# Layer 1 rank-one sums ("M" sums) regrouped: one head and one query half per group, spread over all eight groups, with new step counts on PE, ScalarE and VectorE

A Trainium2 kernel in raw Bass, reviewed for correctness before it was run.

## The reference

~~~python
import numpy as np
import jax
import jax.numpy as jnp
def _softmax(x, axis=-1):
    return jax.nn.softmax(x, axis=axis)
def _gelu(x):
    return jax.nn.gelu(x, approximate=True)
def _silu(x):
    return jax.nn.silu(x)
def _sigmoid(x):
    return jax.nn.sigmoid(x)
def _layernorm(x, axis=-1, eps=1e-5):
    m = jnp.mean(x, axis=axis, keepdims=True)
    v = jnp.var(x, axis=axis, keepdims=True)
    return (x - m) / jnp.sqrt(v + eps)
def _scatter_add(tgt, idx, src, axis=0):
    return tgt.at[idx].add(src)
def _segment_sum(src, seg, n):
    return jax.ops.segment_sum(src, seg, n)
kernel_name = 'mk_adj_resnorm_d2_adj_256_128d64'
def setup_inputs(seed: int = 0):
    np.random.seed(seed)
    _w = jnp.asarray
    def _rec_inputs():
        import jax
        import jax.numpy as jnp
        _gk = jax.random.key(seed)
        x = -0.0005207 + 1.001 * jax.random.normal(jax.random.fold_in(_gk, 1), (8, 2048, 256), jnp.float32)
        _a = jax.random.bernoulli(jax.random.fold_in(_gk, 2), 0.015625, (2048, 2048))
        adj = _a.astype(jnp.int32)
        return x, adj
    x, adj = _rec_inputs()
    def _L0_gnn_setup():
        import jax, jax.numpy as jnp
        import numpy as np
        import math
        CHUNK = 256
        NUM_HEADS = 4
        EPS = 1e-05
        key = jax.random.key(seed)
        ks = jax.random.split(key, 12)
        B, N, F = (4, 2048, 256)
        x = jax.random.normal(ks[0], (B, N, F), dtype=jnp.float32)
        adj_matrix = jax.random.randint(ks[1], (N, N), 0, 2, dtype=jnp.int32)
        s = 1.0 / math.sqrt(F)
        Wq = jax.random.normal(ks[2], (F, F), dtype=jnp.float32) * s
        bq = jnp.zeros((F,), dtype=jnp.float32)
        Wk = jax.random.normal(ks[3], (F, F), dtype=jnp.float32) * s
        bk = jnp.zeros((F,), dtype=jnp.float32)
        Wv = jax.random.normal(ks[4], (F, F), dtype=jnp.float32) * s
        bv = jnp.zeros((F,), dtype=jnp.float32)
        Wo = jax.random.normal(ks[5], (F, F), dtype=jnp.float32) * s
        bo = jnp.zeros((F,), dtype=jnp.float32)
        gamma = jnp.ones((F,), dtype=jnp.float32)
        beta = jnp.zeros((F,), dtype=jnp.float32)
        return {'x': x, 'adj_matrix': adj_matrix, 'Wq': Wq, 'bq': bq, 'Wk': Wk, 'bk': bk, 'Wv': Wv, 'bv': bv, 'Wo': Wo, 'bo': bo, 'gamma': gamma, 'beta': beta}
    _L0_gnn_all = _L0_gnn_setup()
    _L0_gnn_in = {k: v for k, v in _L0_gnn_all.items() if k in ('Wq', 'bq', 'Wk', 'bk', 'Wv', 'bv', 'Wo', 'bo', 'gamma', 'beta', )}
    del _L0_gnn_all
    def _L1_gnn_setup():
        import jax, jax.numpy as jnp
        import numpy as np
        B, N, IN_F = (8, 1024, 256)
        N_H, D_F = (4, 64)
        NEG_SLOPE = 0.2
        key = jax.random.key(seed)
        k1, k2, k3, k4 = jax.random.split(key, 4)
        h = jax.random.normal(k1, (B, N, IN_F), dtype=jnp.float32)
        adj = jax.random.randint(k2, (N, N), 0, 2, dtype=jnp.int32)
        W = jax.random.normal(k3, (IN_F, N_H * D_F), dtype=jnp.float32) * IN_F ** (-0.5)
        a = jax.random.normal(k4, (N_H, 2 * D_F), dtype=jnp.float32) * D_F ** (-0.5)
        return {'h': h, 'adj': adj, 'W': W, 'a': a}
    _L1_gnn_all = _L1_gnn_setup()
    _L1_gnn_in = {k: v for k, v in _L1_gnn_all.items() if k in ('W', 'a', )}
    del _L1_gnn_all
    return {
        "x": x,
        "adj": adj,
        "L0_gnn_Wq": _L0_gnn_in["Wq"],
        "L0_gnn_bq": _L0_gnn_in["bq"],
        "L0_gnn_Wk": _L0_gnn_in["Wk"],
        "L0_gnn_bk": _L0_gnn_in["bk"],
        "L0_gnn_Wv": _L0_gnn_in["Wv"],
        "L0_gnn_bv": _L0_gnn_in["bv"],
        "L0_gnn_Wo": _L0_gnn_in["Wo"],
        "L0_gnn_bo": _L0_gnn_in["bo"],
        "L0_gnn_gamma": _L0_gnn_in["gamma"],
        "L0_gnn_beta": _L0_gnn_in["beta"],
        "L1_gnn_W": _L1_gnn_in["W"],
        "L1_gnn_a": _L1_gnn_in["a"],
    }
def reference(x, adj, L0_gnn_Wq, L0_gnn_bq, L0_gnn_Wk, L0_gnn_bk, L0_gnn_Wv, L0_gnn_bv, L0_gnn_Wo, L0_gnn_bo, L0_gnn_gamma, L0_gnn_beta, L1_gnn_W, L1_gnn_a):
    import jax
    import jax.numpy as jnp
    def _L0_gnn_ref(x, adj_matrix, Wq, bq, Wk, bk, Wv, bv, Wo, bo, gamma, beta):
        import jax, jax.numpy as jnp
        import numpy as np
        import math
        CHUNK = 256
        NUM_HEADS = 4
        EPS = 1e-05
        B, N, Fin = x.shape
        H = NUM_HEADS
        Dout = Wq.shape[0]
        Dh = Dout // H
        Nc = N // CHUNK
        q = (x @ Wq.T + bq).reshape(B, N, H, Dh).transpose(0, 2, 1, 3)
        k = (x @ Wk.T + bk).reshape(B, N, H, Dh).transpose(0, 2, 1, 3)
        v = (x @ Wv.T + bv).reshape(B, N, H, Dh).transpose(0, 2, 1, 3)
        kc = k.reshape(B, H, Nc, CHUNK, Dh)
        vc = v.reshape(B, H, Nc, CHUNK, Dh)
        scores = jnp.einsum('bhnd,bhjcd->bhnjc', q, kc) / jnp.sqrt(jnp.asarray(Dh, dtype=q.dtype))
        scores = jnp.clip(scores, -10.0, 10.0)
        mask = adj_matrix.reshape(N, Nc, CHUNK)[None, None]
        scores = jnp.where(mask == 0, jnp.asarray(-10.0, scores.dtype), scores)
        attn = jax.nn.softmax(scores, axis=-1)
        ctx = jnp.einsum('bhnjc,bhjcd->bhnd', attn, vc)
        ctx = ctx.transpose(0, 2, 1, 3).reshape(B, N, Dout)
        out = ctx @ Wo.T + bo
        out = out + x
        mu = jnp.mean(out, axis=-1, keepdims=True)
        var = jnp.mean(jnp.square(out - mu), axis=-1, keepdims=True)
        out = (out - mu) * jax.lax.rsqrt(var + EPS) * gamma + beta
        return out
    def _L1_gnn_ref(h, adj, W, a):
        import jax, jax.numpy as jnp
        import numpy as np
        B, N, IN_F = (8, 1024, 256)
        N_H, D_F = (4, 64)
        NEG_SLOPE = 0.2
        Wh = (h @ W).reshape(h.shape[0], h.shape[1], N_H, D_F)
        a_src, a_dst = (a[:, :D_F], a[:, D_F:])
        s_src = jnp.einsum('bnhd,hd->bnh', Wh, a_src)
        s_dst = jnp.einsum('bnhd,hd->bnh', Wh, a_dst)
        e = s_src[:, :, None, :] + s_dst[:, None, :, :]
        e = jnp.where(e > 0, e, NEG_SLOPE * e)
        mask = (adj != 0)[None, :, :, None]
        e = jnp.where(mask, e, -jnp.inf)
        alpha = jax.nn.softmax(e, axis=2)
        alpha = jnp.nan_to_num(alpha, nan=0.0)
        h_out = jnp.einsum('bijh,bjhd->bihd', alpha, Wh)
        h_out = h_out.reshape(h.shape[0], h.shape[1], N_H * D_F)
        return jax.nn.elu(h_out)
    x = _layernorm(x + _L0_gnn_ref(x, adj, L0_gnn_Wq, L0_gnn_bq, L0_gnn_Wk, L0_gnn_bk, L0_gnn_Wv, L0_gnn_bv, L0_gnn_Wo, L0_gnn_bo, L0_gnn_gamma, L0_gnn_beta), axis=-1)
    x = _layernorm(x + _L1_gnn_ref(x, adj, L1_gnn_W, L1_gnn_a), axis=-1)
    return x
_drawn_inputs = setup_inputs
def setup_inputs(seed=0):
    import zlib
    import numpy as np
    out = dict(_drawn_inputs(seed))
    spreads = {'L0_gnn_bq': (0.0, 0.269),
     'L0_gnn_bk': (0.0, 2.0),
     'L0_gnn_bv': (0.0, 0.1),
     'L0_gnn_bo': (0.0, 0.1),
     'L0_gnn_gamma': (1.0, 0.2),
     'L0_gnn_beta': (0.0, 0.1)}
    factors = {}
    for name, (base, spread) in spreads.items():
        noise = np.random.default_rng([zlib.crc32(name.encode()), seed]).standard_normal(out[name].shape)
        drawn = base * np.exp(spread * noise) if base else spread * noise
        out[name] = jnp.asarray(drawn.astype(out[name].dtype))
    for name, factor in factors.items():
        out[name] = (out[name] * factor).astype(out[name].dtype)
    return out
~~~

## The kernel before

This version passed the check below.

Parts that the change does not touch are left out, as marked.

~~~python
from contextlib import ExitStack
import concourse.bass as bass
from concourse import mybir
ALU = mybir.AluOpType
ACT = mybir.ActivationFunctionType
AX = mybir.AxisListType
F32 = mybir.dt.float32
F16 = mybir.dt.float16
BF16 = mybir.dt.bfloat16
I32 = mybir.dt.int32
I8 = mybir.dt.int8
P = 128
B, N, F = 8, 2048, 256
H, D = 4, 64
CHUNK = 256
NC = N // CHUNK
NT = N // P
NG = N // 512
FT = F // P
DV = D + 1
CLIP = 80.0
EPS = 1e-5
SHIFT0 = 5.84
SHIFT = 8.3177661667
DX = 2 * DV
HALF = N // 2
CTX_LAG, DEN_LAG, ADD_LAG = 3, 4, 5
UNITS0 = H * NG
UNITS1 = 2 * H * NT
TURNS = ((2, 3, 0, 1), (0, 1, 2, 3), (0, 1, 2, 3))
PREP_BANKS = (0, 1, 2, 6)
STACKED = 16 * 2 * 2 * 2
MF = NT // 2 * (1 + H)
SLOTS = 3
GROUPS1 = 2 * H
def build(nc, x, adj, Wq, bq, Wk, bk, Wv, bv, Wo, bo, gamma, beta, W1, a1, out):
    with ExitStack() as ctx:
        def sb(name, shape, dt):
            return ctx.enter_context(nc.sbuf_tensor(name, shape, dt))
        def sem(name):
            return ctx.enter_context(nc.semaphore(name))
        clip_hi = sb("clip_hi", [P, NT, N], I8)
        edge = sb("edge", [P, NT * N], I8)
        x_keep = sb("x_keep", [P, NT, F], F32)
        reg_t = sb("reg_t", [P, 4096], F32)
        reg_c = sb("reg_c", [P, 4096], F32)
        reg_q = sb("reg_q", [P, NC * H * 2 * DX], F32)
        reg_k = sb("reg_k", [P, 4096], F32)
        v1 = sb("v1", [P, NC * H * 2 * DV], F32)
        w_t = sb("w_t", [P, 4, FT, F], F32)
        w1 = sb("w1", [P, FT, F], F32)
        wa = sb("wa", [P, FT, 2, H], F32)
        nz = sb("nz", [P, 2, N], BF16)
        b_qk = sb("b_qk", [P, 3, FT], F32)
        gamma_all = sb("gamma_all", [P, F], F32)
        beta_all = sb("beta_all", [P, F], F32)
        bias_row = sb("bias_row", [1, F], F32)
        ident = sb("ident", [P, P], F32)
        ident_b = sb("ident_b", [P, P], BF16)
        ones = sb("ones", [4, P], F32)
# ... lines 61 to 82 left out
        probs0_lo = nz[:, :, :].rearrange("p u n -> p (u n)").bitcast(F16).rearrange(
            "p (u j n) -> p u j n", u=4, j=2)
        edge_b = nz[:, :, :].rearrange("p u (j n) -> p u j n", j=NT)
        elu_e = nz[:, :, :].rearrange("p u n -> p (u n)").bitcast(F32).rearrange("p (u t f) -> p u t f", u=2, f=F)
        c_t = reg_k[0:H * NT, 2 * HALF:2 * HALF + P]
        g_bufs = reg_t[:, 2048:4096].bitcast(BF16).rearrange("p (u n) -> p u n", u=4)
        ctxs = reg_c[:, :].rearrange("p (t f) -> p t f", f=F)
# ... lines 90 to 92 left out
        bo_row = reg_c[0:1, 3584:4096].rearrange("p (k f) -> p k f", k=2)
        gat_s = scaled[:, :, :, :].rearrange("p u t d -> p (u t d)")[:, 0:NT // 2 * DV].rearrange(
            "p (t d) -> p t d", d=DV)
        prods = reg_c[:, 0:3 * 2 * H * DX].rearrange("p (u g d) -> p u g d", u=3, d=DX)
        wa_prod = reg_c[:, 2560:2560 + FT * 2 * H * D].rearrange("p (t s h d) -> p t s h d", t=FT, s=2, h=H)
        q16 = reg_q[:, 0:8192].bitcast(F16).rearrange("p (k h n) -> p k h n", k=2, h=H)
        w_hi = reg_q[:, 0:NC * H * DX].bitcast(BF16)
        w_lo = reg_q[:, NC * H * DX:2 * NC * H * DX].bitcast(F16)
        k16 = reg_k[:, :].bitcast(F16)
        k16_v = k16.rearrange("p (c h n) -> p c h n", c=NC, h=H)
        c_all = reg_k[:, 0:2 * HALF].rearrange("p (u n) -> p u n", u=2)
        adj_rows = reg_k[:, :].bitcast(I32).rearrange("p (u n) -> p u n", u=2)
        v_hi = v1[:, 0:NC * H * DV].bitcast(BF16)
        v_lo = v1[:, NC * H * DV:NC * H * DV + NC * H * D].bitcast(F16)
        v_hi_v = v_hi.rearrange("p (c h t d) -> p c h t d", c=NC, h=H, t=2)
        v_lo_v = v_lo.rearrange("p (c h t d) -> p c h t d", c=NC, h=H, t=2)
        v1_v = v1[:, :].rearrange("p (c h t d) -> p c h t d", c=NC, h=H, t=2)
        m_sum = v1[:, :].rearrange("p (t h d) -> p t h d", t=NT, h=H)
        ps = ctx.enter_context(nc.psum_tensor("ps", [P, 8, 512], F32))
        c_dram = nc.dram_tensor("c_scratch", (B, H, N), F32, kind="Internal").ap()
# ... lines 113 to 183 left out
        def _(sp):
# ... lines 185 to 190 left out
            def keep_x(b):
                sp.dma_start(x_keep[:, :, :],
                             x[bass.ds(b, 1), :, :].rearrange("o (t p) f -> p (o t) f", p=P)).then_inc(s_xk, 16)
            def stack(b, p):
                for t in range(2):
                    tok, chunks = slice(t * HALF, t * HALF + HALF), slice(t * NC // 2, (t + 1) * NC // 2)
                    sp.wait_ge(s_lo, b * 16 + 8 * p + 4 * (t + 1))
                    for e in range(2):
                        h, rows = 2 * p + e, slice(D * e, D * e + D)
                        for k in range(2):
                            half = slice(D * k, D * k + D)
                            sp.dma_start(q16[half, :, h, tok], parts[rows, 0:2, tok]).then_inc(s_stack[p][t], 16)
                            sp.dma_start(k16_v[half, chunks, h, :], parts[rows, 2 + k, tok].rearrange(
                                "p (c n) -> p c n", n=CHUNK)).then_inc(s_stack[p][t], 16)
# ... lines 205 to 258 left out
        def _(pool):
# ... lines 260 to 294 left out
            with pool.Fori(0, B) as b:
                pool.wait_ge(s_c1, b * GROUPS1 + 2)
                pool.sem_inc(s_gate_p, 1)
                nc.gpsimd.memset(v_hi_v[:, :, :, :, D:DV].rearrange("p c h t d -> p (c h t) d"),
# ... lines 299 to 317 left out
        def _(pe):
            pe.wait_ge(s_const, 1)
            pe.wait_ge(s_w, 16 * 13)
            for k in range(4):
                for f in range(FT):
# ... lines 323 to 325 left out
                    for t in range(FT):
                        last = nc.tensor.transpose(ps[:, m % 4, t * P:t * P + P],
                                                   w_nat[:, k, t, f * P:f * P + P], ident[:, :])
                    last.then_inc(s_wturn, 1)
            pe.wait_ge(s_wcopy, 4 * FT)
            for f in range(FT):
                last = nc.tensor.matmul(ps[0:1, 4, 0:F], b_qk[:, 2, f:f + 1], w_t[:, 3, f, :],
                                        start=(f == 0), stop=(f == FT - 1))
            last.then_inc(s_bias, 1)
            for t in range(NT):
                pe.wait_ge(s_nz, t + 1)
                for half in range(2):
                    m = 2 * t + half
                    if m >= 4:
                        pe.wait_ge((s_clip_v, s_clip_s)[half], t - 1)
                    bank = ps[:, m % 4, :].bitcast(BF16)
                    for j in range(8):
                        jt = 8 * half + j
                        last = nc.tensor.transpose(bank[:, j * P:j * P + P],
                                                   nz[:, t % 2, jt * P:jt * P + P], ident_b[:, :])
                    last.then_inc(s_adj_t, 1)
            for s in (s_clip_v, s_clip_s):
                pe.wait_ge(s, NT)
            def turn(b, r, groups, src, ready, banks=(0, 1, 2, 3)):
                for g in groups:
                    ready(g)
                    for f in range(FT):
# ... lines 353 to 355 left out
                        for t in range(4):
                            last = nc.tensor.transpose(ps[:, banks[i % 4], t * P:t * P + P],
                                                       src(4 * g + t)[:, f * P:f * P + P], ident[:, :])
                        last.then_inc(s_turn, 1)
            def turned(b, r, n):
                pe.wait_ge(s_turn_c, b * 24 + 8 * r + FT * n)
            def tokens_by_features(m, bank, w, row=None):
                for t in range(2):
                    o = ps[:, bank, t * F:t * F + F]
                    g, tok = m // 2, slice((2 * (m % 2) + t) * P, (2 * (m % 2) + t + 1) * P)
                    for f in range(FT):
                        last = nc.tensor.matmul(o, x_t[:, g, f, tok], w[:, f, :], start=(f == 0),
                                                stop=(f == FT - 1 and row is None))
                    if row is not None:
                        last = nc.tensor.matmul(o, ones[0:1, :], row, start=False, stop=True)
                return last
            def project_qk(b, p):
                for m in range(2 * NG):
# ... lines 374 to 376 left out
                    for f in range(FT):
                        last = nc.tensor.matmul(ps[:, PREP_BANKS[m % 4], :], w_t[:, k, f, p * P:p * P + P],
                                                x_t[:, g, f, :],
                                                start=(f == 0), stop=(f == FT - 1))
                    last.then_inc(s_qk, 1)
            def scores0(b, c, n):
                h, g = n // NG, n % NG
                pe.wait_ge(s_cl, b * (NC * UNITS0) + c * UNITS0 + n + 1)
                for j in range(2):
                    o = ps[:, 2 * (n % 2) + j, :]
                    keys = k16[:, bass.ds(c * (H * CHUNK) + h * CHUNK + j * P, P)]
                    for k in range(2):
                        last = nc.tensor.matmul(o, keys, q16[:, k, h, g * 512:g * 512 + 512],
                                                start=(k == 0), stop=(k == 1))
                last.then_inc(s_s0, 1)
            def context0(b, c, n):
                h = n // NG
                pe.wait_ge(s_lo_v if n % 2 else s_lo_p, b * (NC * UNITS0 // 2) + c * (UNITS0 // 2) + n // 2 + 1)
                pe.wait_ge(s_sc, b * (NC * UNITS0) + c * UNITS0 + n + 1)
                for j in range(2):
                    v = ((v_hi[:, bass.ds(c * (2 * H * DV) + (2 * h + j) * DV, DV)], DV),
                         (v_lo[:, bass.ds(c * (2 * H * D) + (2 * h + j) * D, D)], D))
                    for t in range(4):
                        for i, part in enumerate((probs0_hi, probs0_lo)):
                            for k, (cols, width) in enumerate(v):
                                last = nc.tensor.matmul(
                                    ps[:, 4 + n % 4, t * DV:t * DV + width],
                                    part[:, n % 4, j, t * P:t * P + P], cols,
                                    start=(j == 0 and t == 0 and i == 0 and k == 0), stop=(j == 1 and i == 1),
                                    skip_group_check=True)
                last.then_inc(s_o0, 1)
            def chunk0(b, c, first):
                for n in range(UNITS0):
                    if first and n == 2 * NG:
                        for t in range(2):
                            pe.wait_ge(s_stack[1][t], (b + 1) * STACKED)
                    scores0(b, c, n)
                    if n >= CTX_LAG:
                        context0(b, c, n - CTX_LAG)
                    elif not first:
                        context0(b, c - 1, n - CTX_LAG + UNITS0)
            def sums1(b, g, q, k, first):
                h = g % H
                pe.wait_ge(s_m1, b * UNITS1 + q * 4 + (g * NT + k + 5))
                cols = bass.ds(q * (4 * H * DX) + (k // 2 * 2 * H + 2 * h + k % 2) * DX, DX)
                for t in range(NT // 2):
                    o = ps[:, 3 * (g % 2) + t // SLOTS, t % SLOTS * DX:(t % SLOTS + 1) * DX]
                    for i, part in enumerate((w_hi, w_lo)):
                        last = nc.tensor.matmul(o, g_bufs[:, k, t * P:t * P + P], part[:, cols],
                                                start=(first and i == 0 and t % SLOTS == 0), stop=False,
                                                skip_group_check=True)
                last.then_inc(s_o1, 1)
            def m_step(b, u, q, run):
                step = b * MF + q * 2 + (NT // 2 * run + u)
                cols = slice(0, H) if run == 0 else slice(run - 1, run)
                pe.wait_ge(s_eb, step + 1)
                pe.wait_ge(s_ms, step + 1)
                for j in range(NT):
                    for part in (w_hi, w_lo):
                        y = part.rearrange("p (c h t d) -> p c t h d", c=NC, h=H, t=2)[:, j // 2, j % 2, cols, DV:DX]
                        last = nc.tensor.matmul(ps[:, 6 + u, 0:(cols.stop - cols.start) * DV], edge_b[:, u, j, :], y,
                                                start=(j == 0 and part is w_hi), stop=(j == NT - 1 and part is w_lo))
                last.then_inc(s_mf, 1)
            def quad1(b, g, q, first):
                for k in range(4):
                    sums1(b, g, q, k, first and k == 0)
                    if g <= H and k % 2 == 1:
                        m_step(b, k // 2, q, g)
            def prepare(b):
                pe.wait_ge(s_c1, b * GROUPS1 + 1)
                turn(b, 0, TURNS[0], lambda t: x_in[t // 4][:, t % 4, :],
                     lambda g: pe.wait_ge(s_x[g], 16 * b + 16), PREP_BANKS)
                turned(b, 0, NG)
                for m in range(NC):
                    if m >= 4:
                        pe.wait_ge(s_vc, b * NC + m - 3)
                    tokens_by_features(m, PREP_BANKS[m % 4], w_t[:, 2, :, :]).then_inc(s_v, 1)
                pe.wait_ge(s_vc, b * NC + NC)
                project_qk(b, 0)
                pe.wait_ge(s_lo, b * 16 + 8)
                project_qk(b, 1)
                pe.wait_ge(s_lo, b * 16 + 16)
            def layers(b):
                pe.wait_ge(s_vones, 2 * b + 1)
                for t in range(2):
                    pe.wait_ge(s_stack[0][t], (b + 1) * STACKED)
                chunk0(b, 0, True)
                with pe.Fori(1, NC) as c:
                    chunk0(b, c, False)
                for n in range(UNITS0 - CTX_LAG, UNITS0):
                    context0(b, NC - 1, n)
                turn(b, 1, TURNS[1], lambda t: ctxs[:, t, :],
# ... lines 469 to 476 left out
                for t in range(NT):
                    if t % 4 == 0:
                        turned(b, 2, t // 4 + 1)
                    for f in range(FT):
                        last = nc.tensor.matmul(ps[:, 7, t * 2 * H:(t + 1) * 2 * H],
                                                x_t[:, t // 4, f, t % 4 * P:t % 4 * P + P],
                                                wa[:, f, :, :], start=(f == 0), stop=(f == FT - 1))
                last.then_inc(s_ab, 1)
                for m in range(NC):
                    if m == 1:
                        pe.wait_ge(s_gv, b * 7 + 1)
                        nc.tensor.transpose(ps[0:H, 6, 0:P], gat_max[:, :], ident[:, :]).then_inc(s_ab, 1)
                    if m == 2:
                        pe.wait_ge(s_gv, b * 7 + 3)
                        nc.tensor.matmul(ps[:, 6, 256:256 + H], ones[0:H, :], gat_diag[:, :],
                                         start=True, stop=True).then_inc(s_ab, 1)
                    if m == 3:
                        pe.wait_ge(s_gv, b * 7 + 6)
                        pe.sem_inc(s_gate_t, 1)
                        nc.tensor.transpose(ps[0:H * NT, 6, 384:384 + P],
                                            gat_c[:, :, :].rearrange("p h t -> p (h t)"),
                                            ident[:, :]).then_inc(s_ab, 1)
# ... lines 499 to 501 left out
                pe.wait_ge(s_wl, b * NC + NC)
                for g in range(GROUPS1):
                    pe.wait_ge(s_c1, b * GROUPS1 + g + 1)
                    quad1(b, g, 0, True)
                    with pe.Fori(1, NT // 4) as q:
# ... lines 507 to 513 left out
        def _(act):
            def turn(b, r, groups):
                for g in groups:
                    i = TURNS[r].index(g)
                    for f in range(FT):
                        act.wait_ge(s_turn, b * 24 + 8 * r + FT * i + (FT if r == 0 else f + 1))
                        bank = (PREP_BANKS if r == 0 else range(4))[(FT * i + f) % 4]
                        nc.scalar.activation(x_t[:, g, f, :], ps[:, bank, :], ACT.Copy).then_inc(s_turn_c, 1)
            def high_parts(b, p):
                for m in range(2 * NG):
                    g, k = m // 2, m % 2
                    act.wait_ge(s_qk, b * 16 + 8 * p + m + 1)
                    if p == 1 and m % 4 == 0:
                        act.wait_ge(s_stack[0][m // 4], (b + 1) * STACKED)
                    nc.scalar.activation(parts[:, 2 * k, g * 512:g * 512 + 512], ps[:, PREP_BANKS[m % 4], :], ACT.Identity,
                                         bias=b_qk[:, k, p:p + 1]).then_inc(s_hi, 1)
            def exp0(b, c, n):
                act.wait_ge(s_cl, b * (NC * UNITS0) + c * UNITS0 + n + 3)
                nc.scalar.activation(probs0[:, n % 4, :, :], probs0[:, n % 4, :, :], ACT.Exp,
                                     scale=0.125, bias=consts[:, 2:3]).then_inc(s_e0, 1)
            def scale0(b, c, n, first=False):
                h, g = n // NG, n % NG
                act.wait_ge(s_rd, b * (NC * UNITS0) + c * UNITS0 + n + 1)
                if not first:
                    act.wait_ge(s_add, b * ((NC - 1) * UNITS0) + (c - 1) * UNITS0 + n + 1)
                for t in range(4):
                    dst = ctxs[:, 4 * g + t, h * D:h * D + D] if first else scaled[:, n % 4, t, :]
                    last = nc.scalar.activation(dst, ps[:, 4 + n % 4, t * DV:t * DV + D],
                                                ACT.Copy, scale=rden[:, n % 4, t:t + 1])
                last.then_inc(s_sc, 1)
            def chunk0(b, c, first=False, second=False):
                for n in range(UNITS0):
                    exp0(b, c, n)
                    if first and n == DEN_LAG:
                        for t in range(2):
                            act.wait_ge(s_stack[1][t], (b + 1) * STACKED)
                    if n >= DEN_LAG:
                        scale0(b, c, n - DEN_LAG, first)
                    elif not first:
                        scale0(b, c - 1, n - DEN_LAG + UNITS0, second)
            def edges_b(b, p, u, run):
                act.wait_ge(s_mf, b * MF + p * 2 + (NT // 2 * run + u + 1))
                nc.scalar.activation(edge_b[:, u, :, :],
                                     edge[:, :].rearrange("p (j n) -> p j n", j=NT)[
                                         :, :, bass.ds(p * (2 * P) + (u * P + (HALF if run else 0)), P)],
                                     ACT.Copy).then_inc(s_eb, 1)
            def m_copy(b, p, u, run):
                act.wait_ge(s_mf, b * MF + p * 2 + (NT // 2 * run + u + 3))
                tile, width = H * DV, (DV if run else H * DV)
                to = u * tile + (NT // 2 * tile + (run - 1) * DV if run else 0)
                nc.scalar.activation(v1[:, bass.ds(p * (2 * tile) + to, width)], ps[:, 6 + u, 0:width],
                                     ACT.Copy).then_inc(s_ms, 1)
            def root(b, i, tiles):
                act.wait_ge(s_ag, b * 5 + i)
                nc.scalar.activation(std[:, tiles], mv[:, tiles, 1], ACT.Sqrt, bias=consts[:, 0:1]).then_inc(s_sq, 1)
            def elu_exp(b, g):
                if g >= 2:
                    act.wait_ge(s_y, b * 2 * NG + 2 * (g - 2) + 2)
                nc.scalar.activation(elu_e[:, g % 2, :, :], ctxs[:, 4 * g:4 * g + 4, :],
                                     ACT.Exp).then_inc(s_ee, 1)
            def v_high(b, m):
                act.wait_ge(s_v, b * NC + m + 1)
                nc.scalar.activation(v_hi_v[:, m, :, :, 0:D],
                                     ps[:, PREP_BANKS[m % 4], :].rearrange("p (t h d) -> p h t d", t=2, h=H),
                                     ACT.Copy).then_inc(s_vh, 1)
            def between(b, tail, prepare):
                if prepare:
                    turn(b + 1, 0, TURNS[0])
                if tail:
                    act.wait_ge(s_c1, b * GROUPS1 + GROUPS1 + 2)
                    elu_exp(b, 0)
                for g in range(NG):
                    if tail and g + 1 < NG:
                        elu_exp(b, g + 1)
                    if prepare:
                        v_high(b + 1, 2 * g)
                        v_high(b + 1, 2 * g + 1)
                if prepare:
                    act.wait_ge(s_w, 16 * 13)
                    if tail:
                        act.wait_ge(s_y, (b + 1) * (2 * NG))
                    high_parts(b + 1, 0)
                if tail:
                    root(b, 5, slice(0, NT))
                if prepare:
                    high_parts(b + 1, 1)
            def layers(b):
                chunk0(b, 0, first=True)
                chunk0(b, 1, second=True)
                with act.Fori(2, NC) as c:
                    chunk0(b, c)
                for n in range(UNITS0 - DEN_LAG, UNITS0):
                    scale0(b, NC - 1, n)
                turn(b, 1, TURNS[1])
                for i in range(4):
                    root(b, i + 1, slice(NT // 2 * (i % 2), NT // 2 * (i % 2 + 1)))
                def wh_copy(m):
                    act.wait_ge(s_wh, b * NC + m + 1)
                    nc.scalar.activation(v1_v[:, m, :, :, 0:D],
                                         ps[:, 4 + m % 2, :].rearrange("p (t h d) -> p h t d", t=2, h=H),
                                         ACT.Copy).then_inc(s_whc, 1)
                turn(b, 2, TURNS[2])
                for m in range(3):
                    wh_copy(m)
                act.wait_ge(s_ab, b * 4 + 4)
                nc.scalar.activation(c_t, ps[0:H * NT, 6, 384:384 + P], ACT.Copy).then_inc(s_cr, 1)
                act.wait_ge(s_gv, b * 7 + 6)
                nc.scalar.activation(gat_x[:, :, :, :], gat_nd[:, :, :, :], ACT.Exp, scale=-1.0,
                                     bias=consts[:, 1:2]).then_inc(s_xy, 1)
                nc.scalar.activation(gat_y[:, :, :, :], gat_nd[:, :, :, :], ACT.Exp, scale=-0.2,
                                     bias=consts[:, 1:2]).then_inc(s_xy, 1)
                nc.scalar.activation(gat_c[:, :, :], gat_c[:, :, :], ACT.Exp, scale=-0.8).then_inc(s_xy, 1)
                for m in range(3, NC):
                    wh_copy(m)
                for c in range(NC):
                    act.wait_ge(s_pr, b * 2 * NC + 2 * c + 2)
                    nc.scalar.activation(w_hi[:, c * (2 * H * DX):(c + 1) * (2 * H * DX)],
                                         prods[:, c % 3, :, :].rearrange("p g d -> p (g d)"),
                                         ACT.Copy).then_inc(s_wh_hi, 1)
                act.wait_ge(s_edge, NT)
                for u in range(2):
                    edges_b(b, 0, u, 0)
                for run in range(1 + H):
                    with act.Fori(0, NT // 4 - 1) as p:
                        for u in range(2):
                            m_copy(b, p, u, run)
                            edges_b(b, p + 1, u, run)
                    for u in range(2):
                        m_copy(b, NT // 4 - 1, u, run)
                        if run < H:
                            edges_b(b, 0, u, run + 1)
            act.wait_ge(s_const, 1)
            for t in range(NT):
                act.wait_ge(s_adj_t, 2 * t + 2)
                nc.scalar.activation(clip_hi[:, 8:16, t * P:t * P + P],
                                     ps[:, (2 * t + 1) % 4, :].bitcast(BF16).rearrange("p (j n) -> p j n", j=8),
                                     ACT.Identity, scale=2 * CLIP, bias=consts[:, 3:4]).then_inc(s_clip_s, 1)
            between(-1, False, True)
            with act.Fori(0, B - 1) as b:
                layers(b)
                between(b, True, True)
            layers(B - 1)
            between(B - 1, True, False)
        @block.vector
        def _(dve):
            dve.wait_ge(s_w, 16 * 13)
            for f in range(FT):
                for s in range(2):
                    nc.vector.tensor_tensor(wa_prod[:, f, s, :, :], w1[:, f, :].rearrange("p (h d) -> p h d", h=H),
                                            a_all[:, :, s, :], ALU.mult).then_inc(s_setup, 1)
            nc.vector.tensor_tensor(bias_row[:, :], bo_row[:, 0, :], bo_row[:, 1, :],
                                    ALU.subtract).then_inc(s_setup, 1)
            dve.wait_ge(s_setup, 5)
            for f in range(FT):
                for s in range(2):
# ... lines 669 to 692 left out
            def low_part(b, p, m):
                g, k = m // 2, m % 2
                dve.wait_ge(s_hi, b * 16 + 8 * p + m + 1)
                tok = slice(g * 512, g * 512 + 512)
                nc.vector.scalar_tensor_tensor(out=parts[:, 2 * k + 1, tok], in0=ps[:, PREP_BANKS[m % 4], :],
                                               scalar=b_qk[:, k, p:p + 1], in1=parts[:, 2 * k, tok],
# ... lines 699 to 704 left out
            def clip0(b, c, n):
# ... lines 706 to 709 left out
                nc.vector.scalar_tensor_tensor(out=probs0[:, n % 4, :, :],
                                               in0=ps[:, 2 * (n % 2):2 * (n % 2) + 2, :], scalar=-CLIP,
                                               in1=clip_hi[:, bass.ds(2 * c, 2), g * 512:g * 512 + 512],
                                               op0=ALU.max, op1=ALU.min).then_inc(s_cl, 1)
            def low0(b, c, n):
# ... lines 715 to 717 left out
            def invert0(b, c, n):
                unit = b * (NC * UNITS0) + c * UNITS0 + n
                dve.wait_ge(s_o0, unit + 5)
                dve.wait_ge(s_sc, unit + 1)
                nc.vector.reciprocal(rden[:, n % 4, :], ps[:, 4 + n % 4, D:4 * DV:DV]).then_inc(s_rd, 1)
            def chunk0(b, c, first):
                for n in range(UNITS0):
# ... lines 725 to 727 left out
                    elif not first:
                        invert0(b, c - 1, n - DEN_LAG + UNITS0)
                    if n % 2 == 0 and n >= 1:
                        low0(b, c, n - 1)
                    elif n == 0 and not first:
                        low0(b, c - 1, UNITS0 - 1)
            def stats_of(t, src):
# ... lines 735 to 739 left out
                    last = nc.vector.bn_aggr(mv[:, t, :], stats[:, t, :])
                last.then_inc(s_ag, 1)
            def inverse_root(b, i, tiles):
                dve.wait_ge(s_sq, b * 5 + i)
                nc.vector.reciprocal(rstd[:, tiles], std[:, tiles]).then_inc(s_rs, 1)
                dve.wait_ge(s_rs, b * 5 + i)
            def normalise(t, dst, src):
                return nc.vector.tensor_scalar(dst[:, t, :], src[:, t, :], mv[:, t, 0:1], rstd[:, t:t + 1],
                                               ALU.subtract, ALU.mult)
            def mask1(b, g, q, k):
                half, h = divmod(g, H)
                dve.wait_ge(s_o1, b * UNITS1 + q * 4 + (g * NT + k + 1))
                nd = gat_nd[:, :, :, :].rearrange("p c h t -> p (c h t)")
                nc.vector.scalar_tensor_tensor(out=g_bufs[:, k, :],
                                               in0=c_all[:, g % 2, :],
                                               scalar=nd[:, bass.ds(q * (4 * H) + (k // 2 * 2 * H + 2 * h + k % 2), 1)],
                                               in1=edge[:, bass.ds(q * (4 * N) + (k * N + half * HALF), HALF)],
                                               op0=ALU.is_gt, op1=ALU.mult).then_inc(s_m1, 1)
            def scale1(b, g):
                half, h = divmod(g, H)
                tiles = slice(half * NT // 2, (half + 1) * NT // 2)
                o = ps[:, 3 * (g % 2):3 * (g % 2) + 3, 0:SLOTS * DX].rearrange("p k (s d) -> p k s d", d=DX)
                pieces = ((0, 2, SLOTS), (2, 3, NT // 2 - 2 * SLOTS))
                dve.wait_ge(s_o1, b * UNITS1 + (g + 1) * NT + 4)
                dve.wait_ge(s_ms, b * MF + (MF if half else NT // 2) + 2)
                step = b * 7 * GROUPS1 + 7 * g
                for k0, k1, ns in pieces:
                    t0 = k0 * SLOTS
                    piece = slice(t0, t0 + (k1 - k0) * ns)
                    m = m_sum[:, half * NT // 2 + t0:half * NT // 2 + t0 + (k1 - k0) * ns, h, :]
                    nc.vector.tensor_tensor(gat_s[:, piece, :].rearrange("p (k s) d -> p k s d", s=ns),
                                            m.rearrange("p (k s) d -> p k s d", s=ns), o[:, k0:k1, 0:ns, DV:DX],
                                            ALU.subtract).then_inc(s_d1, 1)
                dve.wait_ge(s_d1, step + 2)
                nc.vector.tensor_tensor(gat_s[:, :, :], gat_s[:, :, :],
                                        gat_c[:, h, tiles].unsqueeze(2).to_broadcast([P, NT // 2, DV]),
                                        ALU.mult).then_inc(s_d1, 1)
                dve.wait_ge(s_d1, step + 3)
                for k0, k1, ns in pieces:
                    t0 = k0 * SLOTS
                    gs = gat_s[:, t0:t0 + (k1 - k0) * ns, :].rearrange("p (k s) d -> p k s d", s=ns)
                    nc.vector.tensor_tensor(gs, o[:, k0:k1, 0:ns, 0:DV], gs, ALU.add).then_inc(s_d1, 1)
                dve.wait_ge(s_d1, step + 5)
                nc.vector.tensor_scalar(gat_den[:, :], gat_s[:, :, D], 1e-37, None, ALU.max).then_inc(s_d1, 1)
                dve.wait_ge(s_d1, step + 6)
                nc.vector.reciprocal(gat_rden[:, :], gat_den[:, :]).then_inc(s_d1, 1)
                dve.wait_ge(s_d1, step + 7)
                nc.vector.tensor_tensor(ctxs[:, tiles, h * D:h * D + D], gat_s[:, :, 0:D],
                                        gat_rden[:, :].unsqueeze(2).to_broadcast([P, NT // 2, D]),
                                        ALU.mult).then_inc(s_c1, 1)
            def between(b, tail, prepare):
                if tail:
                    dve.wait_ge(s_x1m, b + 1)
                for g in range(NG):
                    if tail:
                        dve.wait_ge(s_ee, b * NG + g + 1)
                        s4 = slice(4 * g, 4 * g + 4)
                        nc.vector.scalar_tensor_tensor(out=elu_e[:, g % 2, :, :], in0=elu_e[:, g % 2, :, :], scalar=1.0,
                                                       in1=x_keep[:, s4, :], op0=ALU.min, op1=ALU.add).then_inc(s_y, 1)
# ... lines 799 to 814 left out
                if tail:
                    means(b, 3 * NT, range(NT))
                    inverse_root(b, 5, slice(0, NT))
                for g in range(NG):
                    if tail:
# ... lines 820 to 825 left out
            def layers(b):
# ... lines 827 to 844 left out
                for s, tiles in enumerate(halves):
                    made = b * 2 * NT + NT * s
                    inverse_root(b, 1 + s, slice(tiles[0], tiles[-1] + 1))
                    for t in tiles:
                        nc.vector.scalar_tensor_tensor(out=ctxs[:, t, :], in0=ctxs[:, t, :], scalar=mv[:, t, 0:1],
# ... lines 850 to 859 left out
                for s, tiles in enumerate(halves):
                    inverse_root(b, 3 + s, slice(tiles[0], tiles[-1] + 1))
                    for t in tiles:
                        last = normalise(t, x_keep, ctxs)
# ... lines 864 to 886 left out
                def products(c):
# ... lines 888 to 891 left out
                    for i, f in enumerate((gat_x, gat_y)):
                        nc.vector.tensor_tensor(prods[:, c % 3, :, i * DV:(i + 1) * DV], w,
                                                f[:, c, :, :].rearrange("p h t -> p (h t)").unsqueeze(2)
                                                .to_broadcast([P, 2 * H, DV]), ALU.mult).then_inc(s_pr, 1)
                def low_of_products(c):
                    dve.wait_ge(s_wh_hi, b * NC + c + 1)
                    cols = slice(c * (2 * H * DX), (c + 1) * (2 * H * DX))
                    nc.vector.tensor_tensor(w_lo[:, cols], prods[:, c % 3, :, :].rearrange("p g d -> p (g d)"),
                                            w_hi[:, cols], ALU.subtract).then_inc(s_wl, 1)
                for c in range(NC):
                    products(c)
# ... lines 903 to 922 left out
_INS = ['x', 'adj', 'L0_gnn_Wq', 'L0_gnn_bq', 'L0_gnn_Wk', 'L0_gnn_bk', 'L0_gnn_Wv', 'L0_gnn_bv', 'L0_gnn_Wo',
        'L0_gnn_bo', 'L0_gnn_gamma', 'L0_gnn_beta', 'L1_gnn_W', 'L1_gnn_a']
def kernel(**inputs):
# ... lines 926 to 931 left out
    for name in _INS:
        a = _np.ascontiguousarray(inputs[name])
        arrays[f"in_{name}_dram"] = a
        args.append(nc.dram_tensor(f"in_{name}_dram", a.shape, _mybir.dt.from_np(a.dtype), kind="ExternalInput").ap())
    args.append(nc.dram_tensor("out_0_dram", (B, N, F), F32, kind="ExternalOutput").ap())
# ... lines 937 to 940 left out
~~~

## The change

The correction sums over the edge matrix used to run in five passes during groups 0 to 4: one pass for all heads of the first query half, then one pass per head for the second half. The new version lets each group `g` compute only its own head and half, eight steps per group, so the extra matmuls, the edge casts and the PSUM copies spread evenly over all eight groups. `M_STEPS` replaces `MF` as the per-batch count, and `scale1` waits only for the copies of its own group. The sums land at the same place in `m_sum` as before.

~~~diff
--- before.py
+++ after.py
@@ -29,11 +29,11 @@
 UNITS1 = 2 * H * NT
 TURNS = ((2, 3, 0, 1), (0, 1, 2, 3), (0, 1, 2, 3))
 PREP_BANKS = (0, 1, 2, 6)
 STACKED = 16 * 2 * 2 * 2
-MF = NT // 2 * (1 + H)
 SLOTS = 3
 GROUPS1 = 2 * H
+M_STEPS = GROUPS1 * NT // 2
 def build(nc, x, adj, Wq, bq, Wk, bk, Wv, bv, Wo, bo, gamma, beta, W1, a1, out):
     with ExitStack() as ctx:
         def sb(name, shape, dt):
             return ctx.enter_context(nc.sbuf_tensor(name, shape, dt))
@@ -425,24 +425,24 @@
                         last = nc.tensor.matmul(o, g_bufs[:, k, t * P:t * P + P], part[:, cols],
                                                 start=(first and i == 0 and t % SLOTS == 0), stop=False,
                                                 skip_group_check=True)
                 last.then_inc(s_o1, 1)
-            def m_step(b, u, q, run):
-                step = b * MF + q * 2 + (NT // 2 * run + u)
-                cols = slice(0, H) if run == 0 else slice(run - 1, run)
+            def m_step(b, g, q, u):
+                h = g % H
+                step = b * M_STEPS + q * 2 + (NT // 2 * g + u)
                 pe.wait_ge(s_eb, step + 1)
                 pe.wait_ge(s_ms, step + 1)
                 for j in range(NT):
                     for part in (w_hi, w_lo):
-                        y = part.rearrange("p (c h t d) -> p c t h d", c=NC, h=H, t=2)[:, j // 2, j % 2, cols, DV:DX]
-                        last = nc.tensor.matmul(ps[:, 6 + u, 0:(cols.stop - cols.start) * DV], edge_b[:, u, j, :], y,
+                        y = part.rearrange("p (c h t d) -> p c t h d", c=NC, h=H, t=2)[:, j // 2, j % 2, h, DV:DX]
+                        last = nc.tensor.matmul(ps[:, 6 + u, 0:DV], edge_b[:, u, j, :], y,
                                                 start=(j == 0 and part is w_hi), stop=(j == NT - 1 and part is w_lo))
                 last.then_inc(s_mf, 1)
             def quad1(b, g, q, first):
                 for k in range(4):
                     sums1(b, g, q, k, first and k == 0)
-                    if g <= H and k % 2 == 1:
-                        m_step(b, k // 2, q, g)
+                    if k % 2 == 1:
+                        m_step(b, g, q, k // 2)
             def prepare(b):
                 pe.wait_ge(s_c1, b * GROUPS1 + 1)
                 turn(b, 0, TURNS[0], lambda t: x_in[t // 4][:, t % 4, :],
                      lambda g: pe.wait_ge(s_x[g], 16 * b + 16), PREP_BANKS)
@@ -550,19 +550,18 @@
                     if n >= DEN_LAG:
                         scale0(b, c, n - DEN_LAG, first)
                     elif not first:
                         scale0(b, c - 1, n - DEN_LAG + UNITS0, second)
-            def edges_b(b, p, u, run):
-                act.wait_ge(s_mf, b * MF + p * 2 + (NT // 2 * run + u + 1))
+            def edges_b(b, g, p, u):
+                act.wait_ge(s_mf, b * M_STEPS + p * 2 + (NT // 2 * g + u + 1))
                 nc.scalar.activation(edge_b[:, u, :, :],
                                      edge[:, :].rearrange("p (j n) -> p j n", j=NT)[
-                                         :, :, bass.ds(p * (2 * P) + (u * P + (HALF if run else 0)), P)],
+                                         :, :, bass.ds(p * (2 * P) + (u * P + g // H * HALF), P)],
                                      ACT.Copy).then_inc(s_eb, 1)
-            def m_copy(b, p, u, run):
-                act.wait_ge(s_mf, b * MF + p * 2 + (NT // 2 * run + u + 3))
-                tile, width = H * DV, (DV if run else H * DV)
-                to = u * tile + (NT // 2 * tile + (run - 1) * DV if run else 0)
-                nc.scalar.activation(v1[:, bass.ds(p * (2 * tile) + to, width)], ps[:, 6 + u, 0:width],
+            def m_copy(b, g, p, u):
+                act.wait_ge(s_mf, b * M_STEPS + p * 2 + (NT // 2 * g + u + 3))
+                to = ((g // H * NT // 2 + u) * H + g % H) * DV
+                nc.scalar.activation(v1[:, bass.ds(p * (2 * H * DV) + to, DV)], ps[:, 6 + u, 0:DV],
                                      ACT.Copy).then_inc(s_ms, 1)
             def root(b, i, tiles):
                 act.wait_ge(s_ag, b * 5 + i)
                 nc.scalar.activation(std[:, tiles], mv[:, tiles, 1], ACT.Sqrt, bias=consts[:, 0:1]).then_inc(s_sq, 1)
@@ -631,18 +630,18 @@
                                          prods[:, c % 3, :, :].rearrange("p g d -> p (g d)"),
                                          ACT.Copy).then_inc(s_wh_hi, 1)
                 act.wait_ge(s_edge, NT)
                 for u in range(2):
-                    edges_b(b, 0, u, 0)
-                for run in range(1 + H):
+                    edges_b(b, 0, 0, u)
+                for g in range(GROUPS1):
                     with act.Fori(0, NT // 4 - 1) as p:
                         for u in range(2):
-                            m_copy(b, p, u, run)
-                            edges_b(b, p + 1, u, run)
+                            m_copy(b, g, p, u)
+                            edges_b(b, g, p + 1, u)
                     for u in range(2):
-                        m_copy(b, NT // 4 - 1, u, run)
-                        if run < H:
-                            edges_b(b, 0, u, run + 1)
+                        m_copy(b, g, NT // 4 - 1, u)
+                        if g + 1 < GROUPS1:
+                            edges_b(b, g + 1, 0, u)
             act.wait_ge(s_const, 1)
             for t in range(NT):
                 act.wait_ge(s_adj_t, 2 * t + 2)
                 nc.scalar.activation(clip_hi[:, 8:16, t * P:t * P + P],
@@ -760,9 +759,9 @@
                 tiles = slice(half * NT // 2, (half + 1) * NT // 2)
                 o = ps[:, 3 * (g % 2):3 * (g % 2) + 3, 0:SLOTS * DX].rearrange("p k (s d) -> p k s d", d=DX)
                 pieces = ((0, 2, SLOTS), (2, 3, NT // 2 - 2 * SLOTS))
                 dve.wait_ge(s_o1, b * UNITS1 + (g + 1) * NT + 4)
-                dve.wait_ge(s_ms, b * MF + (MF if half else NT // 2) + 2)
+                dve.wait_ge(s_ms, b * M_STEPS + (NT // 2 * (g + 1) + 2))
                 step = b * 7 * GROUPS1 + 7 * g
                 for k0, k1, ns in pieces:
                     t0 = k0 * SLOTS
                     piece = slice(t0, t0 + (k1 - k0) * ns)
~~~

## The check

The check is the build for the chip, then a run in the instruction-level simulator with its race detector on. The run must end, and the outputs must be finite and agree with the reference within bounds. The ways it can end:

A. it passes
B. a data race: two accesses to the same memory (SBUF, PSUM or DRAM) that nothing orders, a PSUM bank conflict among them
C. a semaphore race: a wait that different increments can meet, or an increment or clear that is not ordered with a wait and can change what the wait sees
D. deadlock or hang: instructions wait on each other for ever, whether the build finds the cycle, the simulator stops, or the run times out
E. NaN or inf turns up in an output or on the way
F. wrong values: finite, but they differ from the reference by more than the check allows
G. a read of memory that was never written or still holds another tile's data, or an access out of bounds
H. the build refuses the kernel: no space, an operand or instruction that the hardware rules do not allow, or a check of the builder such as low-precision accumulation
I. the chip stops the program with an error

## The review, before the run

**Step counts.** `M_STEPS = GROUPS1 * NT // 2` is 64. `m_step` numbers its steps 64b + 8g + 2q + u, with q in 0..3 and u in 0..1. ScalarE walks the same order: two leading `edges_b`, then `m_copy` and the next `edges_b`, with the last `edges_b` dropped at `g + 1 < GROUPS1`. That gives 64 increments each of `s_eb`, `s_mf` and `s_ms` per batch. The offsets in the waits imply that `s_mf` and `s_ms` start at 2, as they did before. `scale1(g)` waits for 64b + 8(g+1) + 2, which is exactly the copies of groups 0..g. Safe.

**Deadlock.** `scale1(g)` needs `m_step(g,3,1)`. PE issues that before group g+1, and it needs only ScalarE. ScalarE needs only PE. No cycle.

**Addresses.** `to` plus `p * (2 * H * DV)` equals ((8·half + 2p + u)·H + h)·DV, which matches `m_sum` "p (t h d)". The edge column 256p + 128u + 1024·half matches the tile. `y` is now [P, 65], against an output `0:DV`. Safe.

**edge_b (bytes of `nz`).** `elu_e` overwrites it after `s_c1` reaches 8b+10. That includes `scale1(7)`, hence all 64 copies and all PE reads. Safe.

**m_sum in `v1`.** The next batch's `v_high` and the pool memset also follow the eighth `scale1`. Safe.

**w_hi/w_lo.** These were already read through group 7 by `sums1`. The last reader is now `m_step(7,3,1)`, issued after the last `s_o1` increment. A hidden reuse keyed on `s_o1` would matter, but the visible reuse (`q16` by `stack`) follows later PE work.

**PSUM banks 6 and 7.** This place deserves the least trust. Previously the last M step ran in group 4, and `scale1(4)` waited for every copy. Bank 6 was therefore idle long before the next batch's preparation. That is why `PREP_BANKS = (0, 1, 2, 6)` could include it while group 7 held banks 3, 4 and 5.

Now group 7 also writes banks 6 and 7. Take b = 0:
- Step 62, `m_step(0,7,3,0)`, writes bank 6. ScalarE reads it in `m_copy(0,7,3,0)`, which raises `s_ms` to 65.
- PE's last step, 63, waits for `s_ms` ≥ 64 (copies through step 61) and `s_eb` ≥ 64. The `edges_b(7,3,1)` behind that last count is issued on ScalarE before `m_copy(7,3,0)`. Neither wait covers the copy of step 62.
- `prepare(1)` waits only for `pe.wait_ge(s_c1, b * GROUPS1 + 1)`, which is 9. With two priming increments that means `scale1(6)`, and `scale1(6)` saw `s_ms` ≥ 58.
- `turn` then fills banks 0, 1, 2 and 6. The fourth set of transposes writes all of bank 6.
- ScalarE's own `turn` comes after its copies, but PE can feel that only through `s_turn_c`, normally when a bank is reused at the fifth set.
- The `s_x` waits concern x loads. The visible layout suggests these use space free early in layer 1, so they would carry no order from group 7's copies.

`scale1(7)` does wait for `s_ms` ≥ 66, but `prepare` does not wait for `scale1(7)`. The ScalarE read of `ps[:, 6, 0:DV]` and the next batch's PE write therefore appear unordered. By elapsed time the copy almost certainly finishes first, since two `sums1` blocks and a 32-matmul step come between, so values would probably be right. A detector that follows semaphores should still report it. The Trainium skill's PSUM page asks for semaphore protection between engines by bank and quadrant, which is missing here.

Bank 7 is next written in the next batch's layers, after PE has waited on ScalarE work that follows its copy. Safe.

**Numerics.** The products and the PSUM accumulation order per column are unchanged.

The residual doubt is hidden code: a wait inside `turn`, or an x load ordered behind the last copies, would close the gap.

Chances: A 17%, B 73%, C 2%, D 3%, E 0.5%, F 2%, G 1%, H 1%, I 0.5%.
Forecast: B

## The result

The version failed with a data race.

~~~text
PsumBankConflict: PSUM bank conflict (core 0): PE WRITE(ps) and the earlier Activation READ(ps) both use PSUM bank 6, partitions 0-31, and nothing orders them: the earlier instruction is Activation instruction #855 and engine PE is only synchronized with Activation instructions through #854. Two engines may not access one 2048-byte PSUM bank within the same 32-partition quadrant at the same time, reads included and whether or not their bytes overlap (here partitions 0-127 on Activation and 0-127 on PE): the bank is one single-ported RAM per partition and the hardware does not arbitrate. On trn2 the NEFF runs to completion and NRT reports TRAINIUM_NC_ERROR_TYPE_PSUM_COLLISION (NRT_EXEC_COMPLETED_WITH_ERR, code 1004), a colliding read can return corrupted data and a colliding Activation or DVE write is mostly dropped; measured for every pairing of a PE write, an Activation read or write and a DVE read or write in one block, clean across quadrants and across banks. Order the two with a semaphore wait, or put them on different banks. (neuron-cc's scheduler fences such pairs, in a pass concourse does not run; Tile serializes the accesses to each PSUM bank.)
Prior Instruction I-11869 : ACT Activation wait:S[m_filled]>=R[Activation_tmp_11866] out=[dt.float32@v1_set+3835:[[4160, 128], [1, 65]]] in=[dt.float32@ps_set+3072:[[4096, 128], [1, 65]], 0, 1, 0] func=ActivationFunctionType.Copy  update:S[m_sum_made]++1
Current Instruction I-5859 :  PE Matmult out=[dt.float32@ps_set+3072:[[4096, 128], [1, 128]]] in=[dt.float32@ident_set:[[128, 128], [1, 128]], dt.float32@reg_k_set+3200:[[4096, 128], [1, 128]]] start_tensor_calc=True stop_tensor_calc=True is_transpose=True tile_size=(128, 128) tile_position=(0, 0) 
~~~

## The repair

A later version passed the same check. Against the failing version:

~~~diff
--- before.py
+++ after.py
@@ -438,18 +438,19 @@
                                                 start=(j == 0 and part is w_hi), stop=(j == NT - 1 and part is w_lo))
                 last.then_inc(s_mf, 1)
             def quad1(b, g, q, first):
                 for k in range(4):
                     sums1(b, g, q, k, first and k == 0)
                     if k % 2 == 1:
                         m_step(b, g, q, k // 2)
             def prepare(b):
                 pe.wait_ge(s_c1, b * GROUPS1 + 1)
+                pe.wait_ge(s_ms, b * M_STEPS + 1)
                 turn(b, 0, TURNS[0], lambda t: x_in[t // 4][:, t % 4, :],
                      lambda g: pe.wait_ge(s_x[g], 16 * b + 16), PREP_BANKS)
                 turned(b, 0, NG)
                 for m in range(NC):
                     if m >= 4:
                         pe.wait_ge(s_vc, b * NC + m - 3)
                     tokens_by_features(m, PREP_BANKS[m % 4], w_t[:, 2, :, :]).then_inc(s_v, 1)
                 pe.wait_ge(s_vc, b * NC + NC)
                 project_qk(b, 0)
~~~

## Why

**The two accesses.** The tool names a ScalarE read and a PE write of PSUM bank 6 (`ps_set+3072` is 6 × 512). The read goes to `v1_set+3835`. That is 59 × 65, and ((8 + 2·3 + 0)·4 + 3) = 59, so the instruction is `m_copy` with g = 7, p = 3, u = 0.

Counting ScalarE's activations up to that point fixes the batch:
- 48 before the batch loop
- 682 in `layers(0)` up to and including the two leading `edges_b`
- 112 for groups 0 to 6
- 12 in the loop of group 7

That makes 854. Activation #855 is therefore `m_copy(0, 7, 3, 0)`, and #854 is `edges_b(0, 7, 3, 1)`.

The PE instruction is a transpose of 128 columns into bank 6. `TURNS[0]` starts with groups 2 and 3. The fourth set of transposes (group 3, f = 1) uses `PREP_BANKS[3]`, which is 6. So this is the opening `turn` of `prepare(1)`.

**Why nothing orders them.** Step 62 (g = 7, q = 3, u = 0) writes bank 6, and #855 copies it out. The offsets in the waits imply that `s_ms` starts at 2, so that copy raises it to 65. PE's waits after step 62 fall short of it, among them:
- Step 63 waits for `s_ms` ≥ 64, which covers copies through step 61.
- Step 63 also waits for `s_eb` ≥ 64. The 64th `edges_b` is #854, which is why the tool says "only synchronized with Activation instructions through #854".
- `pe.wait_ge(s_c1, b * GROUPS1 + 1)` is 9 for b = 1. That proves `scale1(6)`, which waited for `s_ms` ≥ 58.
- The `s_x` waits evidently carried no order from #855.

In the old schedule `if g <= H` ended the M steps in group 4. Every `scale1` of the second half waited for all copies (`MF if half`), so the same `s_c1` wait also freed bank 6. Dropping that guard and narrowing the wait in `scale1` removed this cover, while `prepare` stayed as it was.

**The repair.** It adds one line, `pe.wait_ge(s_ms, b * M_STEPS + 1)`. For b = 1 this is 65, meaning 63 copies, the last of them #855. The semaphore is raised by the conflicting read itself, so the line cures the fault rather than hiding it.

It does not wait for the copy of step 63, and need not. That copy reads bank 7, which `prepare` does not write. `turned(b, 0, NG)` later makes PE wait for ScalarE work that follows that copy.

For b = 0 the wait is 1, which the starting value already meets. It cannot deadlock, because #855 needs only step 62, which PE has already issued.

The new addresses in `m_copy`, the column choice in `edges_b` and the narrower `y` have nothing to do with the failure. The repair leaves them alone.

**Not settled.** The runs do not show whether the two accesses ever overlap in time, or what the extra wait costs. Putting the wait directly before the bank 6 transposes should also suffice (not run).

## On a chip

It could do harm: the Trainium skill's PSUM page says that a matmul write and a ScalarE read of one bank and quadrant at once raise `PSUM_COLLISION` and mostly give the reader wrong data. The code makes overlap unlikely, since step 63's 32 matmuls and three sets of transposes stand between step 63's waits and the write. Nothing guarantees that order, and no chip run is shown.

## The review in hindsight

The forecast was right, and it named the bank, the copy and the missing wait. The deciding step was to number the last trips: "Neither wait covers the copy of step 62", set beside `prepare(1)`'s wait of 9, which reaches only `scale1(6)` and `s_ms` ≥ 58. It also identified `edges_b(7,3,1)` as the last ScalarE instruction that PE was known to follow, which is the tool's #854.

The other half of the argument was to ask why the unchanged `prepare` had been safe before. The answer was that the M steps used to end in group 4, so bank 6 was idle by then. The review left open that an `s_x` wait or a line in `turn` might close the gap, and the run shows that neither did. No real flaw appears. Its remark that the copy almost certainly finishes first rests on instruction counts and is still untested.

## What to carry to other kernels

When work is spread over more groups or trips, list the banks and buffers it now holds later than before. Then recheck every unchanged wait of the next phase that reuses them, because an old wait may have covered the last reader only through the old schedule. For the final one or two trips, write down the exact semaphore value that the last reader produces and compare it with what the next writer waits for. On PSUM, do this by bank and quadrant, reads included, as the Trainium skill's PSUM page asks.
